# A change to a kernel

A Trainium2 kernel in raw Bass. Each change is traced through the code before it is run; then its result is given, and at the end why.

## The inputs

The reference program's inputs, by name, type and shape:

~~~text
x: float32 [50000, 128]
src: int32 [25000]
dst: int32 [25000]
edge_attr_128: float32 [25000, 128]
edge_type_8: int32 [25000]
edge_weight: float32 [25000]
L0_gnn_w1a: float32 [128, 64]
L0_gnn_b1a: float32 [64]
L0_gnn_w1b: float32 [64, 64]
L0_gnn_b1b: float32 [64]
L0_gnn_w2a: float32 [64, 256]
L0_gnn_b2a: float32 [256]
L0_gnn_w2b: float32 [256, 256]
L0_gnn_b2b: float32 [256]
L0_gnn_wl: float32 [256, 128]
L0_gnn_bl: float32 [128]
L1_gnn_bases: float32 [4, 128, 128]
L1_gnn_w_comp: float32 [8, 4]
L2_gnn_W: float32 [128, 128]
L2_gnn_bias: float32 [128]
L3_gnn_W: float32 [3, 128, 128]
L3_gnn_att_src: float32 [3, 128]
L3_gnn_att_dst: float32 [3, 128]
L3_gnn_W_e: float32 [3, 128, 128]
L3_gnn_att_edge: float32 [3, 128]
L3_gnn_bias: float32 [3, 128]
L3_gnn_ln_gamma: float32 [3, 128]
L3_gnn_ln_beta: float32 [3, 128]
~~~

## The kernel

This version passes the check below. Parts that the changes do not touch are left out, as marked.

~~~python
from contextlib import ExitStack
import numpy as np
import concourse.bass as bass
from concourse import mybir
F32 = mybir.dt.float32
I32 = mybir.dt.int32
BF16 = mybir.dt.bfloat16
ALU = mybir.AluOpType
ACT = mybir.ActivationFunctionType
AXX = mybir.AxisListType.X
N = 50000
E = 25000
D = 128
H = 64
CE = 127
G4 = 4
# ... lines 17 to 19 left out
AG = CHUNKS // G4
SLOTS = 128 * CHUNKS
GN = 128 * G4
DG = -(-N // GN)
NPAD = DG * GN
XW = D + 4
MW = D + 1
COPIES = 28
RE = 2 * CE
EPS = 1e-5
FAR = 1 << 17
BIG = 1e30
# ... lines 32 to 44 stand in the diff
    while n or a:
        w = None
        if own and len(plan) > 1:
            w = own.pop(0)
        elif pieces and at >= ready[pieces[0][0]]:
            w = pieces.pop(0)
# ... lines 51 to 57 stand in the diff
    return plan
def steps(eng, count, lag, step, first=1):
    full = (count - 1) // UN
# ... lines 61 to 65 left out
    for i in range(full * UN, count + lag):
        step(i // UN, i % UN)
def written_out(count, lag, step):
    for i in range(count + lag):
# ... lines 70 to 72 left out
def wait(eng, sem, value):
    if not isinstance(value, int) or value > 0:
        eng.wait_ge(sem, value)
class Chain:
    def __init__(self, eng, sem, per):
        self.eng, self.sem, self.per, self.j = eng, sem, per, per
# ... lines 79 to 85 left out
    def last(self, hold=None):
        if hold:
            hold(self.eng, (self.sem, self.n * self.per + self.j))
# ... lines 89 to 93 left out
class Net:
# ... lines 95 to 97 left out
    def scope(self, phase):
        ctx = ExitStack()
        nc = self.nc
        def sb(name, shape, dt=F32):
            return ctx.enter_context(nc.sbuf_tensor(f"{phase}_{name}", shape, dt))
        def ps(name, shape=(128, 512)):
            return ctx.enter_context(nc.psum_tensor(f"{phase}_{name}", list(shape), F32))
        sems = []
        def sem(name):
            sems.append(nc.alloc_semaphore(name=f"{phase}_{name}"))
            return sems[-1]
# ... lines 109 to 112 left out
        return ctx, sb, ps, sem
    def part(self, name):
        mem = ExitStack()
        nc = self.nc
        def sb(n, shape, dt=F32):
            return mem.enter_context(nc.sbuf_tensor(f"{name}_{n}", shape, dt))
        def ps(n, shape=(128, 512)):
            return mem.enter_context(nc.psum_tensor(f"{name}_{n}", list(shape), F32))
        return mem, sb, ps
    def allocate(self, ctx):
# ... lines 123 to 126 left out
        def sb(name, shape, dt=F32):
            return ctx.enter_context(nc.sbuf_tensor(name, shape, dt))
        def dram(name, rows, width, dt=F32):
            return nc.dram_tensor(name, (rows, width), dt, kind="Internal").ap()
        self.ident = sb("ident", [128, 128])
# ... lines 132 to 145 left out
        self.wx = sb("wx", [D, 3, XW])
        self.bet = sb("bet", [128, D]); self.wgam = sb("wgam", [D, D]); self.mean_col = sb("mean_col", [D, 1])
        self.cxt = sb("cxt", [D, 3]); self.ca = sb("ca", [128, 3])
        self.goes = sb("goes", [ROWP, 256]); self.pre = sb("pre", [ROWP, 256]); self.flag_goes = sb("flag_goes", [1, ROWP])
        self.eps = sb("eps", [128, 1])
# ... lines 151 to 153 left out
        self.th = [dram(f"t_gat{l}", SLOTS + NPAD, XW) for l in range(3)]
# ... lines 155 to 162 left out
    def allocate_early(self, ctx):
        nc = self.nc
        def sb(name, shape, dt=F32):
            return ctx.enter_context(nc.sbuf_tensor(name, shape, dt))
# ... lines 167 to 185 left out
        self.wg = sb("wg", [D, D])
# ... lines 187 to 189 left out
    def hold(self, eng, *waits):
        waits = [(sem, v if isinstance(v, int) else eng.to_reg(v)) for sem, v in waits]
        eng.wait_ge(self.begun, 1)
        for sem, value in waits:
            wait(eng, sem, value)
    def slots(self, t, k, u, lag=0):
        v = t[0:SLOTS, :].rearrange("(p c) f -> p c f", p=128)
        return v[:, bass.ds((UN * k + u - lag) * G4, G4), :]
    def nodes(self, t, k, u, lag=0, base=SLOTS):
        v = t[base:base + NPAD, :].rearrange("(g p j) f -> g p j f", p=128, j=G4)
        return v[bass.ds(UN * k + u - lag, 1), :, :, :].rearrange("g p j f -> p (g j) f")
    def weights_parts(self, sb, ps, sem):
# ... lines 202 to 208 left out
        p_t = ps("p_t"); p_w = ps("p_w"); p_c = ps("p_c"); p_x = ps("p_x"); mean2 = sb("mean2", [128, 6]); even = sem("even")
        loaded, ready, folded, turned, kept, made = (
            sem("w_loaded"), sem("ready"), sem("folded"), sem("w_turned"), sem("kept"), sem("made"))
# ... lines 212 to 245 left out
        def fill(pool):
            nc.gpsimd.memset(self.ident[:], 0.0).then_inc(ready, 1)
            nc.gpsimd.memset(ones[:], 1.0).then_inc(ready, 1)
            nc.gpsimd.memset(self.eps[:], EPS).then_inc(ready, 1)
            nc.gpsimd.memset(spread[:, 3, :], 0.0).then_inc(zeroed, 1)
            nc.gpsimd.memset(begin[:], 0.0).then_inc(self.begun, 1)
            pool.wait_ge(ready, 3)
            nc.gpsimd.affine_select(out=self.ident[:], in_=self.ident[:], compare_op=ALU.not_equal,
                                    fill=1.0, base=0, pattern=[[-1, 128]],
                                    channel_multiplier=1).then_inc(ready, 1)
            nc.gpsimd.iota(self.iota[:], pattern=[[1, 128]], base=0, channel_multiplier=0,
                           allow_small_or_imprecise_dtypes=True).then_inc(ready, 1)
        def fold(dve):
# ... lines 259 to 261 left out
            dve.wait_ge(ready, 5)
            for n, (w, v) in enumerate(((wraw, asr), (wraw, adr), (we, aer))):
                nc.vector.tensor_tensor(prod[:, n], w[:], v[:], ALU.mult).then_inc(folded, 1)
            nc.vector.memset(self.wx[:], 0.0).then_inc(folded, 1)
            nc.vector.memset(self.cx[:], 0.0).then_inc(folded, 1)
            dve.wait_ge(folded, 5)
            nc.vector.tensor_copy(self.wx[:, :, 0:D], wraw[:]).then_inc(folded, 1)
            nc.vector.tensor_reduce(self.wx[:, :, D], prod[:, 0], AXX, ALU.add).then_inc(folded, 1)
            nc.vector.tensor_reduce(self.wx[:, :, D + 2], prod[:, 1], AXX, ALU.add).then_inc(folded, 1)
# ... lines 271 to 276 left out
            nc.vector.tensor_copy(w2bt[:].rearrange("p a b -> p (a b)"), p_t[:]).then_inc(kept, 1)
            nc.vector.tensor_reduce(mean2[:, 0:1], p_x[:, 3 * D:4 * D], AXX, ALU.add).then_inc(even, 1)
# ... lines 279 to 283 left out
            nc.vector.tensor_scalar(self.wg[:], p_x[:, 3 * D:4 * D], mean2[:, 0:1], None, ALU.subtract).then_inc(kept, 1)
            nc.vector.tensor_scalar(self.bg[:], self.bg[:], mean2[:, 1:2], None, ALU.subtract).then_inc(even, 1)
            nc.vector.tensor_tensor(self.bases[:], self.bases[:], self.over(mean2[:, 2:6], D), ALU.subtract).then_inc(even, 1)
            nc.vector.memset(self.mean_col[:], 1.0 / D).then_inc(kept, 1)
            nc.vector.tensor_scalar(self.wgam[:], self.ident[:], -1.0 / D, gcol[:, 2:3], ALU.add, ALU.mult).then_inc(kept, 1)
# ... lines 289 to 291 left out
            nc.vector.tensor_copy(self.cx[:, 1:3, :], p_c[:, 0:2 * XW].rearrange("p (a b) -> p a b", a=2)).then_inc(kept, 1)
# ... lines 293 to 298 left out
            nc.vector.tensor_reduce(mean[:, 0, :], self.wx[:, :, 0:D], AXX, ALU.add).then_inc(kept, 1)
# ... lines 300 to 306 left out
            over = lambda n: mean[:, n, :].rearrange("p (l o) -> p l o", o=1).to_broadcast([128, 3, D])
# ... lines 308 to 337 left out
    def segments_parts(self, sb, ps, sem):
# ... lines 339 to 400 left out
        def find(dve):
# ... lines 402 to 418 left out
            at = lambda t: halves(t[:])[:, :, 1:128]
# ... lines 420 to 484 left out
    def phase_start(self):
        nc = self.nc
        ctx, sb, ps, sem = self.scope("st")
        with ctx:
            w_load, w_store, w_fill, w_fold, w_turn, ready = self.weights_parts(sb, ps, sem)
# ... lines 490 to 519 left out
    def ring_rows(self, rounds, group):
        if isinstance(group, int) and group == AG - 1:
            return 16 * (G4 * (rounds - 1) + len(self.filled(group)))
        return 16 * G4 * rounds
# ... lines 524 to 580 left out
    def norm_apply(self, out, rows, rs, nb, tiles=range(G4)):
        for j in tiles:
            last = self.nc.scalar.activation(out[:, j, :], rows[:, j, :], ACT.Identity,
                                             bias=nb[:, j:j + 1], scale=rs[:, j:j + 1])
# ... lines 585 to 587 left out
    def dense_part(self, block, sem, pool_program):
        nc, a = self.nc, self.a
        mem, sb, ps = self.part("de")
        with mem:
# ... lines 592 to 600 left out
            p_x, p_a, p_b, p_o = (ps(n) for n in ("p_x", "p_a", "p_b", "p_o"))
            p_c = ps("p_c", (128, 2, 512))
            p_h = ps("p_h", (128, 2, 512))
# ... lines 604 to 808 left out
    def select_group(self, m, k, u, lag, weight=None, tiles=range(G4)):
# ... lines 810 to 841 left out
        for w, sem in enumerate(sems):
# ... lines 843 to 848 left out
    def gin1_part(self, block, sem, xs, arrived, turned, taken):
        nc, a = self.nc, self.a
        mem, sb, ps = self.part("g1")
        with mem:
            fl = sb("fl", [128, UN, GN], BF16)
            at = sb("at", [D, 2, GN]); rt = sb("rt", [D, 2, GN]); ha = sb("ha", [H, GN]);
# ... lines 855 to 858 left out
            p_t = ps("p_t", (128, 2, 512)); p_x, p_r, p_a, p_b, p_h = (
                ps(n) for n in ("p_x", "p_r", "p_a", "p_b", "p_h"))
# ... lines 861 to 979 left out
                        nc.vector.tensor_tensor_scan(at[:, w], fl[:, v], p_t[:, w], first, ALU.mult, ALU.add).then_inc(s["dve_s"], 1)
# ... lines 981 to 1006 left out
    def phase_dense_gin1(self):
        nc = self.nc
        ctx, sb, ps, sem = self.scope("dg")
        with ctx:
            ring = sb("g_ring", [128, UN, G4, MW])
# ... lines 1012 to 1016 left out
    def phase_gin2(self):
        nc = self.nc
        ctx, sb, ps, sem = self.scope("g2")
        with ctx:
            ring = sb("ring", [128, UN, G4, H]); xd = sb("xd", [128, UN, G4, D]); fl = sb("fl", [128, UN, GN], BF16)
            at = sb("at", [H, 2, GN]); rt = sb("rt", [H, 2, GN])
# ... lines 1023 to 1025 left out
            p_t = ps("p_t", (128, 2, 512))
            p_c0, p_c1 = (ps(n) for n in ("p_c0", "p_c1")); p_o = ps("p_o", (128, 2, 512))
            garr = [sem(f"garr{u}") for u in range(UN)]
# ... lines 1029 to 1126 left out
            def _(act):
                def step(k, u):
                    i = UN * k + u
                    def rectify(t):
                        if live(k, u, 3, AG):
                            act.wait_ge(s["pe_c"], 2 * (i - 3) + t + 1)
                            wait(act, s["pe_o"], i - 4)
                            nc.scalar.activation(hh[:, (u - 3) % 2, t, :], (p_c0, p_c1)[t][:], ACT.Relu,
                                                 bias=self.b2a[:, t:t + 1]).then_inc(s["act_c"], 1)
# ... lines 1136 to 1157 left out
            def _(dve):
# ... lines 1159 to 1213 left out
                def step(k, u):
# ... lines 1215 to 1230 left out
                    if live(k, u, 1, AG):
# ... lines 1232 to 1240 left out
                        nc.vector.tensor_tensor_scan(at[:, w], fl[0:H, f], p_t[0:H, w], start, ALU.mult, ALU.add).then_inc(s["dve_s"], 1)
                    if live(k, u, 2, AG):
                        dve.wait_ge(s["dve_s"], i - 1)
                        wait(dve, s["pe_c"], 2 * (i - 3))
                        nc.vector.tensor_tensor(rt[:, u % 2], self.hidden(i - 2), at[:, u % 2], ALU.add).then_inc(s["dve_r"], 1)
# ... lines 1246 to 1258 left out
    def phase_rgcn(self):
        nc = self.nc
        ctx, sb, ps, sem = self.scope("rg")
        with ctx:
            ring = sb("ring", [128, UN, G4, D]); x1 = sb("x1", [128, UN, G4, D])
# ... lines 1264 to 1267 left out
            p_t = ps("p_t"); p_b = [ps(f"p_b{j}") for j in range(G4)]; p_s = [ps(f"p_s{w}") for w in range(2)]
            garr = [sem(f"garr{u}") for u in range(UN)]
# ... lines 1270 to 1298 left out
            def _(pe):
                def step(k, u):
# ... lines 1301 to 1319 left out
                    if live(k, u, 0, AG):
                        pe.wait_ge(garr[u], self.ring_rows(k + 1, i))
# ... lines 1322 to 1334 left out
            def _(act):
                def step(k, u):
# ... lines 1337 to 1375 left out
                    if live(k, u, 6, AG):
# ... lines 1377 to 1379 left out
                        nc.scalar.activation(sd[:, w], ss[:, w], ACT.Sqrt, bias=self.eps[:], scale=1.0 / D).then_inc(s["act_sd"], 1)
# ... lines 1381 to 1383 left out
                    if live(k, u, 0, AG):
                        act.wait_ge(s["pe_t"], i + 1)
                        wait(act, s["pe_b"], (i - 1) * G4)
                        nc.scalar.activation(gt[:, u % 2, :], p_t[:], ACT.Copy).then_inc(s["act_t"], 1)
                    norm((0, 1))
                    carry(3)
                    if live(k, u, 5, AG):
# ... lines 1391 to 1393 left out
                        nc.scalar.activation(sq[:, w % 2], r[:, w], ACT.Square).then_inc(s["act_sq"], 1)
# ... lines 1395 to 1398 left out
            def _(dve):
                parts = Chain(dve, sem("parts"), 4)
                def step(k, u):
# ... lines 1402 to 1433 left out
                    if live(k, u, 6, AG):
# ... lines 1435 to 1437 left out
                        nc.vector.reciprocal(rs[:, w], sd[:, w]).then_inc(s["dve_rs"], 1)
# ... lines 1439 to 1443 left out
                    if live(k, u, 8, AG):
# ... lines 1445 to 1448 left out
                        nc.vector.tensor_tensor(z[:, u % 2, 2:4, :], x2[:, w, 2:4, :], self.over(dis, D), ALU.mult).then_inc(s["dve_z"], 1)
# ... lines 1450 to 1455 left out
    def gat_rows(self, xt, p_h, layer, tiles=range(G4)):
# ... lines 1457 to 1460 left out
    def mean_squares(self, p_q, sq):
        for j in range(G4):
            last = self.nc.tensor.matmul(p_q[:, j:j + 1], sq[:, j * D:(j + 1) * D], self.mean_col[:], start=True, stop=True)
        return last
    def over(self, col, width):
        return col.rearrange("p (c o) -> p c o", o=1).to_broadcast([128, col.shape[1], width])
    def gat_rows_out(self, rows, p_h, inv=None, half=(0, 1)):
        for b in half:
# ... lines 1469 to 1471 left out
            else:
                last = self.nc.vector.tensor_tensor(rows[:, 2 * b:2 * b + 2, :], t, self.over(inv[:, 2 * b:2 * b + 2], XW), ALU.mult)
        return last
    def gat_att(self, rows, p_h, group, half=(0, 1)):
        for b in half:
            last = self.nc.vector.tensor_copy(self.att_s[:, bass.ds(group * G4 + 2 * b, 2), :],
                                              p_h[:, b, 0:2 * XW].rearrange("p (b f) -> p b f", b=2)[:, :, D:D + 3])
        return last
    def phase_gcn(self):
        nc = self.nc
        ctx, sb, ps, sem = self.scope("gc")
        with ctx:
            ring = sb("ring", [128, UN, G4, D]); x2 = sb("x2", [128, UN, G4, D]); fl = sb("fl", [128, UN, GN], BF16)
# ... lines 1485 to 1495 stand in the diff
            block = ctx.enter_context(nc.Block())
            @block.gpsimd
            def _(pool):
                for i in range(AG):
                    self.gather_group(pool, i, self.row4_i, self.t4, ring, D, garr, s["pe_t"])
            @block.sync
# ... lines 1502 to 1507 stand in the diff
                        sp.dma_start(fl[:, u], f).then_inc(arrivedf[u], 16)
                    if live(k, u, 1, AG):
                        w = (u - 1) % UN
                        wait(sp, s["dve_v"], i - 1 - UN + 1)
# ... lines 1512 to 1515 left out
                        sp.dma_start(self.slots(self.x3, k, u, 7), x3[:, w]).then_inc(outx[w], 16)
                    if live(k, u, 9, AG):
# ... lines 1518 to 1535 stand in the diff
                        for j in range(G4):
                            t = nc.tensor.transpose(p_x[:, j * D:(j + 1) * D], x3[:, (u - 7) % UN, j, :], self.ident[:])
# ... lines 1538 to 1552 stand in the diff
                def step(k, u):
                    i = UN * k + u
                    if live(k, u, 5, AG):
# ... lines 1556 to 1558 left out
                        nc.scalar.activation(sd[:, w], ss[:, w], ACT.Sqrt, bias=self.eps[:], scale=1.0 / D).then_inc(s["act_sd"], 1)
                    if live(k, u, 8, AG):
# ... lines 1561 to 1563 left out
                        for b in range(2):
                            last = nc.scalar.activation(h0[:, u % 2, 2 * b:2 * b + 2, :], p_h[:, b, 0:2 * XW].rearrange("p (b f) -> p b f", b=2), ACT.Copy)
                        last.then_inc(s["act_h"], 1)
                        act.wait_ge(s["act_h"], i - 7)
                        nc.scalar.activation(self.att_s[:, bass.ds((i - 8) * G4, G4), :], h0[:, u % 2, :, D:D + 3], ACT.Copy).then_inc(s["act_att"], 1)
                    if live(k, u, 7, AG):
                        act.wait_ge(s["pe_x"], i - 6)
                        wait(act, s["pe_h"], i - 7)
                        nc.scalar.activation(x3t[:], p_x[:], ACT.Copy).then_inc(s["act_x"], 1)
                    if live(k, u, 6, AG):
                        w = (u - 6) % UN
                        act.wait_ge(s["dve_rs"], i - 5)
                        self.stored(act, outx, k, u, 6)
                        wait(act, s["pe_x"], i - 6 - UN + 1)
                        for j in range(G4):
                            last = nc.scalar.activation(x3[:, w, j, :], v[:, w, j, :], ACT.Copy, scale=rs[:, w, j:j + 1])
                        last.then_inc(s["act_x3"], 1)
                    if live(k, u, 4, AG):
                        w = u % UN
# ... lines 1583 to 1588 stand in the diff
                def step(k, u):
                    i = UN * k + u
                    if live(k, u, 3, AG):
# ... lines 1592 to 1594 left out
                    if live(k, u, 3, AG):
                        w = (u - 3) % UN
                        dve.wait_ge(s["pe_g"], i - 2)
# ... lines 1598 to 1604 stand in the diff
                    if live(k, u, 1, AG):
                        f, w = (u - 1) % UN, (u - 1) % 2
                        dve.wait_ge(s["pe_t"], i)
                        dve.wait_ge(arrivedf[f], 16 * (k + (0 if u < 1 else 1)))
                        wait(dve, s["pe_g"], i - 2)
                        if isinstance(i, int) and i == 1:
                            start = 0.0
# ... lines 1612 to 1618 stand in the diff
                        wait(dve, s["act_x3"], i - 5 - UN + 1)
                        nc.vector.reciprocal(rs[:, w], sd[:, w]).then_inc(s["dve_rs"], 1)
                    if live(k, u, 4, AG):
                        w = u % UN
                        dve.wait_ge(s["act_sq"], i - 3)
                        wait(dve, s["act_sd"], i - 4 - UN + 1)
                        nc.vector.tensor_reduce(ss[:, w], sq[:, u % 2], AXX, ALU.add).then_inc(s["dve_ss"], 1)
                written_out(AG, 5, step)
    def phase_gat(self, layer):
# ... lines 1628 to 1634 stand in the diff
            nh = sb("nh", [128, UN, G4, XW]); nnt = sb("nnt", [D, 2, GN]); nsq = sb("nsq", [D, 2, GN])
            nsd = sb("nsd", [128, 2, G4]); ninv = sb("ninv", [128, 2, G4])
            ah = sb("ah", [128, UN, G4, XW]); fl = sb("fl", [128, UN, GN], BF16)
            tt = sb("tt", [D, NT, GN]); ant = sb("ant", [D, 2, GN]); asq = sb("asq", [D, 2, GN])
# ... lines 1639 to 1647 left out
            p_nt, p_at, p_q, p_w = ps("p_nt"), ps("p_at"), ps("p_q"), ps("p_w")
            p_nh = ps("p_nh", (128, 2, 512)); p_ah = ps("p_ah", (128, 2, 512))
            narr = [sem(f"narr{u}") for u in range(UN)]; aarr = [sem(f"aarr{u}") for u in range(UN)]; farr = [sem(f"farr{u}") for u in range(UN)]
            nout = [sem(f"nout{u}") for u in range(3)]; aout = [sem(f"aout{u}") for u in range(3)]
            got = [sem(f"got{b}") for b in range(len(batches))]
# ... lines 1653 to 1659 left out
            else:
                nhn = sb("nhn", [128, 3, G4, XW]); ahn = sb("ahn", [128, 3, G4, XW])
            pe_nt, act_nt, act_nq, pe_nq, pe_nh, dve_ninv, dve_nhn = (
                sem(n) for n in ("pe_nt", "act_nt", "act_nq", "pe_nq", "pe_nh", "dve_ninv", "dve_nhn"))
# ... lines 1664 to 1669 left out
            idp = self.ident[0:ROWP, 0:ROWP]
            halves = lambda x: x.rearrange("q (p j) -> q j p", j=2)
# ... lines 1672 to 1685 stand in the diff
            items = [x for tick in made for x in tick]
            place = {x: k for k, x in enumerate(items)}
# ... lines 1688 to 1693 left out
            last_rows = (N - (DG - 1) * GN) // G4
            batch_of = lambda g: [b for b, (r0, r1) in enumerate(batches) if 2 * r0 <= g * G4 < 2 * r1][0]
            block = ctx.enter_context(nc.Block())
            @block.gpsimd
            def _(pool):
# ... lines 1699 to 1702 left out
                if last_layer:
# ... lines 1704 to 1710 left out
                                in_=x[:, k % XR, j, :], in_offset=None, bounds_check=N - 1,
                                oob_is_err=False).then_inc(xput[k % XR], 16)
# ... lines 1713 to 1725 stand in the diff
                    wait(sp, dve_as, g - UN + 1)
                    flags = self.flags[g * GN:(g + 1) * GN].rearrange("(o n) -> o n", o=1).to_broadcast([128, GN])
                    sp.dma_start(fl[:, g % UN], flags).then_inc(farr[g % UN], 16)
                def sums(i):
                    if i + 2 < AG:
                        load(i + 2)
                    if 0 <= i - 4 < AG and not last_layer:
                        g = i - 4
                        sp.wait_ge(dve_ahn, g + 1)
                        sp.dma_start(self.slots(self.th[layer + 1], 0, g), ahn[:, g % 3]).then_inc(aout[g % 3], 16)
# ... lines 1736 to 1742 left out
                def result(k):
                    kind, g = items[k]
                    if kind == "n":
# ... lines 1746 to 1748 left out
                        sp.dma_start(t, x[0:min(128, (N - g * GN) // G4), k % XR]).then_inc(xout[k % XR], 16)
# ... lines 1750 to 1759 left out
                for t, (n, a, w) in enumerate(plan):
                    if n is not None:
                        nodes(n)
                    if a is not None:
                        sums(a)
                    if last_layer:
                        for k in produced(t):
                            after_item(k)
                if last_layer:
                    for k in range(len(items), len(items) + 6):
                        after_item(k)
                    for u in range(XR):
                        k = max(k for k in range(len(items)) if k % XR == u)
                        wait(sp, xout[u], sent[k])
# ... lines 1774 to 1792 stand in the diff
                        self.mean_squares(p_q, nsq[:, g % 2]).then_inc(pe_nq, 1)
                        pe.wait_ge(act_nt, g + 1)
                        if last_layer:
                            wait(pe, dve_y, place["n", g - 2] + 1 if g >= 2 else 0)
                            for j in range(G4):
                                t = nc.tensor.matmul(p_nh[:, g % 2, j * D:(j + 1) * D], nnt[:, g % 2, j * D:(j + 1) * D], self.wgam[:],
                                                     start=True, stop=True)
                            t.then_inc(pe_nh, 1)
                        else:
                            wait(pe, dve_nhn, g)
                            self.gat_rows(nnt[:, g % 2], p_nh, layer + 1).then_inc(pe_nh, 1)
                def sums(i):
# ... lines 1805 to 1811 left out
                    if 0 <= i - 3 < AG:
# ... lines 1813 to 1815 left out
                        self.mean_squares(p_q, asq[:, g % 2]).then_inc(pe_aq, 1)
# ... lines 1817 to 1823 left out
                        else:
                            wait(pe, dve_ahn, g)
                            self.gat_rows(ant[:, g % 2], p_ah, layer + 1).then_inc(pe_ah, 1)
# ... lines 1827 to 1882 left out
                for n, a, w in plan:
                    if n is not None:
                        nodes(n)
                    if a is not None:
                        sums(a)
                    if w is not None:
                        if w[0] is None:
                            own_weights(w[1])
                        else:
                            weights(*w)
            @block.scalar
# ... lines 1894 to 1906 stand in the diff
                        nc.scalar.activation(nsd[:, g % 2], p_q[:, 0:G4], ACT.Sqrt, bias=self.eps[:]).then_inc(act_sd, 1)
                def sums(i):
# ... lines 1909 to 1915 left out
                    if 0 <= i - 2 < AG:
# ... lines 1917 to 1919 left out
                        nc.scalar.activation(ant[:, g % 2], tt[:, g % NT], ACT.Identity, bias=bias).then_inc(act_at, 1)
                        nc.scalar.activation(asq[:, g % 2], tt[:, g % NT], ACT.Square, bias=bias).then_inc(act_aq, 1)
                    if 0 <= i - 3 < AG:
# ... lines 1923 to 1925 left out
                        nc.scalar.activation(asd[:, g % 2], p_q[:, 0:G4], ACT.Sqrt, bias=self.eps[:]).then_inc(act_sd, 1)
# ... lines 1927 to 1938 left out
                def root(k):
                    act.wait_ge(dve_ss, k + 1)
                    wait(act, dve_inv2, k - XR + 1)
                    nc.scalar.activation(sd2[:, k % XR], ssy[:, k % XR], ACT.Sqrt, bias=self.eps[:], scale=1.0 / D).then_inc(act_sd2, 1)
# ... lines 1943 to 1948 left out
                def square(k):
                    act.wait_ge(dve_y, k + 1)
                    wait(act, dve_ss, k - 1)
                    nc.scalar.activation(sqy[:, k % 2], x[:, k % XR], ACT.Square).then_inc(act_qy, 1)
                def after_item(k):
                    for lag, work in ((1, square), (3, root), (5, result)):
                        if 0 <= k - lag < len(items):
                            work(k - lag)
# ... lines 1957 to 1963 stand in the diff
                        if last_layer and 0 <= a - 3 < AG:
                            after_item(place["a", a - 3])
                    if w is not None and w[0] is not None:
                        weights(*w)
                if last_layer:
# ... lines 1969 to 1971 left out
            def _(dve):
# ... lines 1973 to 1986 left out
                def result(k):
# ... lines 1988 to 1990 left out
                    nc.vector.reciprocal(inv2[:, u], sd2[:, u]).then_inc(dve_inv2, 1)
                    if items[k][0] == "n":
                        dve.wait_ge(dve_inv2, k + 1)
                        nc.vector.tensor_tensor(x[:, u, 2:4, :], x[:, u, 2:4, :], self.over(inv2[:, u, 2:4], D), ALU.mult).then_inc(dve_res, 1)
                def row_sum(k):
                    dve.wait_ge(act_qy, k + 1)
# ... lines 1997 to 2003 stand in the diff
                            wait(dve, dve_y, place["n", g - 2] + 1 if g >= 2 else 0)
                            nc.vector.reciprocal(ninv[:, g % 2], nsd[:, g % 2]).then_inc(dve_ninv, 1)
                            dve.wait_ge(pe_nh, g + 1)
                            dve.wait_ge(dve_ninv, g + 1)
                            row_update(place["n", g], p_nh[:, g % 2], ninv[:, g % 2])
                            return
                        wait(dve, dve_nhn, g - 1)
                        nc.vector.reciprocal(ninv[:, g % 2], nsd[:, g % 2]).then_inc(dve_ninv, 1)
                        dve.wait_ge(pe_nh, g + 1)
                        wait(dve, nout[g % 3], 16 * (g // 3))
                        dve.wait_ge(dve_ninv, g + 1)
                        self.gat_rows_out(nhn[:, g % 3], p_nh, ninv[:, g % 2]).then_inc(dve_nhn, 1)
                def sums(i):
                    if 0 <= i - 1 < AG:
# ... lines 2018 to 2031 left out
                        nc.vector.tensor_tensor_scan(tt[:, g % NT], fl[:, g % UN], p_at[:], first, ALU.mult, ALU.add).then_inc(dve_as, 1)
# ... lines 2033 to 2040 left out
                    if 0 <= i - 3 < AG:
                        g = i - 3
                        dve.wait_ge(act_sd, roots["a", g])
                        if last_layer:
                            wait(dve, dve_y, place["a", g - 2] + 1 if g >= 2 else 0)
                            nc.vector.reciprocal(ainv[:, g % 2], asd[:, g % 2]).then_inc(dve_ainv, 1)
# ... lines 2047 to 2051 left out
                        nc.vector.reciprocal(ainv[:, g % 2], asd[:, g % 2]).then_inc(dve_ainv, 1)
# ... lines 2053 to 2057 left out
                def own_weights(part):
                    if part == 0:
# ... lines 2060 to 2072 left out
                        nc.vector.tensor_tensor(own[:], own[:], self.deg[:, :, 1 + layer], ALU.add).then_inc(dve_k, 1)
# ... lines 2074 to 2087 left out
                    if part == 3:
# ... lines 2089 to 2092 left out
                        nc.vector.scalar_tensor_tensor(out=base[:], in0=fill[:], scalar=self.ca[0:ROWP, layer:layer + 1],
                                                       in1=self.edge_t[:, layer], op0=ALU.add, op1=ALU.add).then_inc(dve_k, 1)
# ... lines 2095 to 2172 left out
                def after_item(k):
                    for lag, work in ((2, row_sum), (4, result)):
                        if 0 <= k - lag < len(items):
                            work(k - lag)
                for t, (n, a, w) in enumerate(plan):
                    if w is not None:
                        if w[0] is None:
                            own_weights(w[1])
                        else:
# ... lines 2182 to 2188 stand in the diff
                        if last_layer and 0 <= a - 3 < AG:
                            after_item(place["a", a - 3])
                if last_layer:
                    for k in range(len(items), len(items) + 4):
                        after_item(k)
def resnorm_gnn(nc, args, out):
    net = Net(nc, args, out)
    with ExitStack() as ctx:
        net.allocate(ctx)
        with ExitStack() as early:
            net.allocate_early(early)
# ... lines 2200 to 2204 left out
        for layer in range(3):
# ... lines 2206 to 2235 left out
~~~

## The check

Each version is built for the chip and then run in the instruction-level simulator with its race detector on. The run must end, and the outputs must be finite and agree with the reference within bounds. A version can fail by a data race, a semaphore race, a deadlock, NaN or inf, wrong values, a read of memory that it has not written, or a refusal by the build. The simulator fills memory that was never written with NaN and refuses most reads of bytes that still belong to an earlier tile. The race detector takes semaphore waits and drains, with what follows from them, as order. Queue order serves between TensorE's matmuls and transposes, except in the row-tile case below; on another engine it does not order a compute instruction's write after an earlier compute instruction's read, whatever the distance. It also counts as data races, when nothing orders them, two engines on one PSUM bank and 32-partition quadrant, reads included; two matmuls from different row tiles of one tiling mode into one bank and quadrant; and two Pool instructions in which different Q7 cores both read or both write the same 16 partitions, the cores being counted from each operand's start partition. A wait on an engine's compute instruction covers its earlier compute instructions. Most reads of SBUF or PSUM bytes last written under another tensor's name are refused, padding included.

## Change 1, to the kernel above

~~~diff
--- before.py
+++ after.py
@@ -32,13 +32,14 @@
 UN = 4
 FIRST = 24
 EVERY = 5
+EARLY = 24
 XR = 10
 BATCHES = ((0, 32), (32, 64), (64, ROWP))
 LAST_BATCHES = ((0, ROWP),)
 PLAN = BATCHES, (96, 190, 290), 2.6, 2.6
 LAST_PLAN = LAST_BATCHES, (280,), 3.4, 5.0
-def gat_plan(batches, ready, node_time, sum_time):
-    n, a = list(range(DG + 4)), list(range(AG + 6))
+def gat_plan(batches, ready, node_time, sum_time, groups=DG):
+    n, a = list(range(groups + 4)), list(range(AG + 6))
     pieces = [(b, part) for b in range(len(batches)) for part in range(9 if b else 8)]
     own = [(None, part) for part in range(4)]
     plan, at, open_to = [], 0.0, 0
@@ -51,7 +52,7 @@
         i = a.pop(0) if a and (a[0] < open_to or open_to == AG) else None
         plan.append((n.pop(0) if n else None, i, w))
         at += node_time * (plan[-1][0] is not None) + sum_time * (i is not None)
-        if not n and i is None:
+        if pieces and not n and i is None:
             at = max(at, ready[pieces[0][0]])
         if w is not None and w[1] == (8 if w[0] else 7):
             open_to = 2 * batches[w[0]][1] // G4
@@ -1485,11 +1486,19 @@
             at = sb("at", [D, 2, GN]); v = sb("v", [128, UN, G4, D]); sq = sb("sq", [128, 2, G4, D])
             x3 = sb("x3", [128, UN, G4, D]); x3t = sb("x3t", [D, GN]); h0 = sb("h0", [128, 2, G4, XW])
             ss = sb("ss", [128, UN, G4]); sd = sb("sd", [128, UN, G4]); rs = sb("rs", [128, UN, G4])
-            p_t = ps("p_t", (128, 2, 512)); p_g = ps("p_g", (128, 2, 512)); p_x = ps("p_x"); p_h = ps("p_h", (128, 2, 512))
+            nh = sb("nh", [128, G4, XW]); nnt = sb("nnt", [D, GN]); nsq = sb("nsq", [D, GN])
+            nsd = sb("nsd", [128, G4]); ninv = sb("ninv", [128, G4]); nhn = sb("nhn", [128, G4, XW])
+            p_nt, p_n, p_q = ps("p_nt"), ps("p_n"), ps("p_q")
+            p_t = ps("p_t"); p_g = ps("p_g"); p_x = ps("p_x"); p_h = ps("p_h", (128, 2, 512))
             garr = [sem(f"garr{u}") for u in range(UN)]
             arrived = [sem(f"arrived{u}") for u in range(UN)]
             arrivedf = [sem(f"arrivedf{u}") for u in range(UN)]
             outx = [sem(f"outx_{u}") for u in range(UN)]; outh = [sem(f"outh_{u}") for u in range(2)]
+            narr, nout = sem("narr"), sem("nout")
+            pe_nt, act_nt, act_nq, pe_nq, act_nsd, dve_ninv, pe_n, dve_n = (
+                sem(n) for n in ("pe_nt", "act_nt", "act_nq", "pe_nq", "act_nsd", "dve_ninv", "pe_n", "dve_n"))
+            pairs = p_n[:, 0:2 * XW].rearrange("p (j f) -> p j f", j=2)
+            early = lambda i, lag: [(i - lag) // 2] if i >= lag and (i - lag) % 2 == 0 and (i - lag) // 2 < EARLY else []
             names = ("pe_t", "dve_s", "pe_g", "dve_b", "dve_v", "act_sq", "dve_ss", "act_sd", "dve_rs", "act_x3",
                      "pe_x", "act_x", "pe_h", "act_h", "act_att")
             s = {n: sem(n) for n in names}
@@ -1502,6 +1511,9 @@
             def _(sp):
                 def step(k, u):
                     i = UN * k + u
+                    for g in early(i, 1):
+                        wait(sp, pe_nt, g)
+                        sp.dma_start(nh[:], self.nodes(self.th[0], 0, g)).then_inc(narr, 16)
                     if live(k, u, 0, AG):
                         wait(sp, s["dve_s"], i - UN + 1)
                         f = self.flags[bass.ds(i * GN, GN)].rearrange("(o n) -> o n", o=1).to_broadcast([128, GN])
@@ -1518,18 +1530,26 @@
                         w = (u - 9) % 2
                         sp.wait_ge(s["act_h"], i - 8)
                         sp.dma_start(self.slots(self.th[0], k, u, 9), h0[:, w]).then_inc(outh[w], 16)
+                    for g in early(i, 6):
+                        sp.wait_ge(dve_n, 2 * g + 2)
+                        sp.dma_start(self.nodes(self.th[1], 0, g), nhn[:]).then_inc(nout, 16)
                 written_out(AG, 9, step)
                 self.all_stored(sp, outx, AG)
                 self.all_stored(sp, outh, AG)
+                sp.wait_ge(nout, 16 * EARLY)
             @block.tensor
             def _(pe):
+                def early_rows(tiles):
+                    for j in tiles:
+                        t = nc.tensor.matmul(p_n[:, (j % 2) * XW:(j % 2 + 1) * XW], nnt[:, j * D:(j + 1) * D], self.wx[:, 1, :], start=True, stop=True)
+                    return t
                 def step(k, u):
                     i = UN * k + u
                     if live(k, u, 1, AG):
                         f, w = (u - 1) % UN, (u - 1) % 2
-                        self.hold(pe, (garr[f], self.ring_rows(k + (0 if u < 1 else 1), i - 1)), (s["dve_s"], i - 2))
+                        self.hold(pe, (garr[f], self.ring_rows(k + (0 if u < 1 else 1), i - 1)), (s["dve_s"], i - 1))
                         for j in range(G4):
-                            t = nc.tensor.transpose(p_t[:, w, j * D:(j + 1) * D], ring[:, f, j, :], self.ident[:])
+                            t = nc.tensor.transpose(p_t[:, j * D:(j + 1) * D], ring[:, f, j, :], self.ident[:])
                         t.then_inc(s["pe_t"], 1)
                     if live(k, u, 7, AG):
                         self.hold(pe, (s["act_x3"], i - 6), (s["act_x"], i - 7))
@@ -1538,15 +1558,31 @@
                         t.then_inc(s["pe_x"], 1)
                     if live(k, u, 2, AG):
                         pe.wait_ge(s["dve_s"], i - 1)
-                        wait(pe, s["dve_v"], i - 3)
+                        wait(pe, s["dve_v"], i - 2)
                         for j in range(G4):
-                            t = nc.tensor.matmul(p_g[:, u % 2, j * D:(j + 1) * D], at[:, u % 2, j * D:(j + 1) * D], self.wg[:],
+                            t = nc.tensor.matmul(p_g[:, j * D:(j + 1) * D], at[:, u % 2, j * D:(j + 1) * D], self.wg[:],
                                                  start=True, stop=True)
                         t.then_inc(s["pe_g"], 1)
+                    for g in early(i, 5):
+                        pe.wait_ge(dve_n, 2 * g + 1)
+                        early_rows((2, 3)).then_inc(pe_n, 1)
                     if live(k, u, 7, AG):
                         pe.wait_ge(s["act_x"], i - 6)
                         wait(pe, s["act_h"], i - 7)
                         self.gat_rows(x3t, p_h, 0).then_inc(s["pe_h"], 1)
+                    for g in early(i, 3):
+                        pe.wait_ge(act_nq, g + 1)
+                        wait(pe, act_nsd, g)
+                        self.mean_squares(p_q, nsq).then_inc(pe_nq, 1)
+                        pe.wait_ge(act_nt, g + 1)
+                        wait(pe, dve_n, 2 * g)
+                        early_rows((0, 1)).then_inc(pe_n, 1)
+                    for g in early(i, 2):
+                        pe.wait_ge(narr, 16 * (g + 1))
+                        wait(pe, act_nq, g)
+                        for j in range(G4):
+                            t = nc.tensor.transpose(p_nt[:, j * D:(j + 1) * D], nh[:, j, 0:D], self.ident[:])
+                        t.then_inc(pe_nt, 1)
                 written_out(AG, 7, step)
             @block.scalar
             def _(act):
@@ -1583,6 +1619,15 @@
                         act.wait_ge(s["dve_v"], i - 3)
                         wait(act, s["dve_ss"], i - 5)
                         nc.scalar.activation(sq[:, u % 2], v[:, w], ACT.Square).then_inc(s["act_sq"], 1)
+                    for g in early(i, 4):
+                        act.wait_ge(pe_nq, g + 1)
+                        wait(act, dve_ninv, g)
+                        nc.scalar.activation(nsd[:], p_q[:, 0:G4], ACT.Sqrt, bias=self.eps[:]).then_inc(act_nsd, 1)
+                    for g in early(i, 3):
+                        act.wait_ge(pe_nt, g + 1)
+                        wait(act, pe_n, 2 * g)
+                        nc.scalar.activation(nnt[:], p_nt[:], ACT.Identity, bias=self.cxt[:, 0:1]).then_inc(act_nt, 1)
+                        nc.scalar.activation(nsq[:], p_nt[:], ACT.Square, bias=self.cxt[:, 0:1]).then_inc(act_nq, 1)
                 written_out(AG, 8, step)
             @block.vector
             def _(dve):
@@ -1598,7 +1643,7 @@
                         wait(dve, s["act_x3"], i - 3 - UN + 1)
                         self.hold(dve, (s["dve_b"], i - 2))
                         for j in range(G4):
-                            last = nc.vector.scalar_tensor_tensor(out=v[:, w, j, :], in0=p_g[:, w % 2, j * D:(j + 1) * D],
+                            last = nc.vector.scalar_tensor_tensor(out=v[:, w, j, :], in0=p_g[:, j * D:(j + 1) * D],
                                                                   scalar=self.dis[:, bass.ds((i - 3) * G4 + j, 1)],
                                                                   in1=x2[:, w, j, :], op0=ALU.mult, op1=ALU.add)
                         last.then_inc(s["dve_v"], 1)
@@ -1612,7 +1657,18 @@
                         else:
                             self.hold(dve, (s["dve_s"], i - 1))
                             start = at[:, u % 2, GN - 1:GN]
-                        nc.vector.tensor_tensor_scan(at[:, w], fl[:, f], p_t[:, w], start, ALU.mult, ALU.add).then_inc(s["dve_s"], 1)
+                        nc.vector.tensor_tensor_scan(at[:, w], fl[:, f], p_t[:], start, ALU.mult, ALU.add).then_inc(s["dve_s"], 1)
+                    for g in early(i, 5):
+                        dve.wait_ge(act_nsd, g + 1)
+                        wait(dve, dve_n, 2 * g)
+                        nc.vector.reciprocal(ninv[:], nsd[:]).then_inc(dve_ninv, 1)
+                        dve.wait_ge(pe_n, 2 * g + 1)
+                        wait(dve, nout, 16 * g)
+                        dve.wait_ge(dve_ninv, g + 1)
+                        nc.vector.tensor_tensor(nhn[:, 0:2, :], pairs, self.over(ninv[:, 0:2], XW), ALU.mult).then_inc(dve_n, 1)
+                    for g in early(i, 6):
+                        dve.wait_ge(pe_n, 2 * g + 2)
+                        nc.vector.tensor_tensor(nhn[:, 2:4, :], pairs, self.over(ninv[:, 2:4], XW), ALU.mult).then_inc(dve_n, 1)
                     if live(k, u, 5, AG):
                         w = (u - 5) % UN
                         dve.wait_ge(s["act_sd"], i - 4)
@@ -1628,7 +1684,9 @@
         nc = self.nc
         last_layer = layer == 2
         batches = LAST_BATCHES if last_layer else BATCHES
-        plan = gat_plan(*LAST_PLAN) if last_layer else gat_plan(*PLAN)
+        early = EARLY if layer == 0 else 0
+        ND = DG - early
+        plan = gat_plan(*(LAST_PLAN if last_layer else PLAN), ND)
         NT = 2 if last_layer else 3
         ctx, sb, ps, sem = self.scope(f"t{layer}")
         with ctx:
@@ -1672,14 +1730,14 @@
             msg = lambda c: self.msgs[:, c, 0:D]
             roots = {}
             for n, a, w in plan:
-                if n is not None and 0 <= n - 2 < DG:
+                if n is not None and 0 <= n - 2 < ND:
                     roots["n", n - 2] = len(roots) + 1
                 if a is not None and 0 <= a - 3 < AG:
                     roots["a", a - 3] = len(roots) + 1
             made = []
             for n, a, w in plan:
                 made.append([])
-                if n is not None and 0 <= n - 2 < DG:
+                if n is not None and 0 <= n - 2 < ND:
                     made[-1].append(("n", n - 2))
                 if a is not None and 0 <= a - 3 < AG:
                     made[-1].append(("a", a - 3))
@@ -1713,13 +1771,13 @@
             @block.sync
             def _(sp):
                 def nodes(i):
-                    if i < DG:
+                    if i < ND:
                         wait(sp, pe_nt, i - UN + 1)
-                        sp.dma_start(nh[:, i % UN], self.nodes(self.th[layer], 0, i)).then_inc(narr[i % UN], 16)
-                    if 0 <= i - 4 < DG and not last_layer:
+                        sp.dma_start(nh[:, i % UN], self.nodes(self.th[layer], 0, early + i)).then_inc(narr[i % UN], 16)
+                    if 0 <= i - 4 < ND and not last_layer:
                         g = i - 4
                         sp.wait_ge(dve_nhn, g + 1)
-                        sp.dma_start(self.nodes(self.th[layer + 1], 0, g), nhn[:, g % 3]).then_inc(nout[g % 3], 16)
+                        sp.dma_start(self.nodes(self.th[layer + 1], 0, early + g), nhn[:, g % 3]).then_inc(nout[g % 3], 16)
                 def load(g):
                     wait(sp, dve_aw, g - UN + 1)
                     sp.dma_start(ah[:, g % UN], self.slots(self.th[layer], 0, g)).then_inc(aarr[g % UN], 16)
@@ -1774,19 +1832,19 @@
                         wait(sp, xput[u], put[k])
                 else:
                     for u in range(3):
-                        sp.wait_ge(nout[u], 16 * ((DG - u + 2) // 3))
+                        sp.wait_ge(nout[u], 16 * ((ND - u + 2) // 3))
                         sp.wait_ge(aout[u], 16 * ((AG - u + 2) // 3))
             @block.tensor
             def _(pe):
                 def nodes(i):
-                    if 0 <= i - 1 < DG:
+                    if 0 <= i - 1 < ND:
                         g = i - 1
                         pe.wait_ge(narr[g % UN], 16 * (g // UN + 1))
                         wait(pe, act_nq, g)
                         for j in range(G4):
                             t = nc.tensor.transpose(p_nt[:, j * D:(j + 1) * D], nh[:, g % UN, j, 0:D], self.ident[:])
                         t.then_inc(pe_nt, 1)
-                    if 0 <= i - 2 < DG:
+                    if 0 <= i - 2 < ND:
                         g = i - 2
                         pe.wait_ge(act_nq, g + 1)
                         wait(pe, act_sd, roots["n", g] - 1)
@@ -1894,13 +1952,13 @@
             def _(act):
                 bias = self.cxt[:, layer:layer + 1]
                 def nodes(i):
-                    if 0 <= i - 1 < DG:
+                    if 0 <= i - 1 < ND:
                         g = i - 1
                         act.wait_ge(pe_nt, g + 1)
                         wait(act, pe_nh, g - 1)
                         nc.scalar.activation(nnt[:, g % 2], p_nt[:], ACT.Identity, bias=bias).then_inc(act_nt, 1)
                         nc.scalar.activation(nsq[:, g % 2], p_nt[:], ACT.Square, bias=bias).then_inc(act_nq, 1)
-                    if 0 <= i - 2 < DG:
+                    if 0 <= i - 2 < ND:
                         g = i - 2
                         act.wait_ge(pe_nq, g + 1)
                         wait(act, dve_ninv, g - 1)
@@ -1957,7 +2015,7 @@
                 for t, (n, a, w) in enumerate(plan):
                     if n is not None:
                         nodes(n)
-                        if last_layer and 0 <= n - 2 < DG:
+                        if last_layer and 0 <= n - 2 < ND:
                             after_item(place["n", n - 2])
                     if a is not None:
                         sums(a)
@@ -1997,7 +2055,7 @@
                     wait(dve, act_sd2, k - XR + 1)
                     nc.vector.tensor_reduce(ssy[:, k % XR], sqy[:, k % 2], AXX, ALU.add).then_inc(dve_ss, 1)
                 def nodes(i):
-                    if 0 <= i - 2 < DG:
+                    if 0 <= i - 2 < ND:
                         g = i - 2
                         dve.wait_ge(act_sd, roots["n", g])
                         if last_layer:
@@ -2182,7 +2240,7 @@
                             weights(*w)
                     if n is not None:
                         nodes(n)
-                        if last_layer and 0 <= n - 2 < DG:
+                        if last_layer and 0 <= n - 2 < ND:
                             after_item(place["n", n - 2])
                     if a is not None:
                         sums(a)
~~~

### Trace

1. Hunks in order.
- Constants: `EARLY = 24`.
- `gat_plan` gains `groups=DG`, and its `at` bump gains a `pieces and` guard.
- `phase_gcn` allocation: SBUF `nh`, `nnt`, `nsq`, `nsd`, `ninv`, `nhn`; PSUM `p_nt`, `p_n`, `p_q`; `p_t` and `p_g` drop from two banks to one; semaphores `narr`, `nout`, `pe_nt`, `act_nt`, `act_nq`, `pe_nq`, `act_nsd`, `dve_ninv`, `pe_n`, `dve_n`.
- GCN sync: loads of `th[0]` nodes (lag 1), stores to `th[1]` nodes (lag 6), final wait on `nout`.
- GCN tensor: tighter waits `dve_s, i - 1` and `dve_v, i - 2`; early work at lags 5, 3, 2.
- GCN scalar: early work at lags 4 and 3, after everything else in the step.
- GCN vector: single-bank reads; early work at lags 5 and 6, placed after the lag-1 scan.
- `phase_gat`: `DG` becomes `ND`, DMA indices shift by `early`.

2. Plan. DG = ceil(50000/512) = 98, so ND is 74 in layer 0 and 98 otherwise. `gat_plan(*(LAST_PLAN if last_layer else PLAN), ND)` fills five positional parameters. Could the shorter node list index an empty `pieces`? The guard `if pieces and not n and i is None` closes that.

3. PSUM space. `p_nt`, `p_n`, `p_q`, `p_t`, `p_g`, `p_x` take one bank each and `p_h` two: 8 banks, which is exactly what the Trainium skill gives per partition. Widths: `p_n` uses 2·132 = 264 fp32 of 512, so each pair fits. SBUF grows by about 8.2 KiB per partition, while `phase_gat` opens larger sets; the full total cannot be formed from the printed lines.

4. Single-bank `p_t` and `p_g`. PE step i transposes group i-1 after `dve_s >= i-1`, so the scan of group i-2 is done. PE step i writes `p_g` for group i-2 after `dve_v >= i-2`, so group i-3 has been read. DVE does group i-3 in its step i, at lag 3, waiting for `pe_g >= i-2`, which PE step i-1 supplies. Both reuses are ordered, and this pair forms no cycle.

5. Is each early buffer protected?
- `nh`: the load waits `pe_nt >= g`, so transposes of g-1 are done.
- `p_nt`: transposes wait `act_nq >= g`, which covers both ScalarE reads.
- `nnt`, `nsq`: rewritten after `pe_n >= 2g`, past all matmuls of g-1.
- `p_q`: `act_nsd >= g`.
- `nsd`: `dve_ninv >= g`.
- `ninv`: `dve_n >= 2g`.
- `nhn`: `nout >= 16g`.
- `p_n`: the first pair of g waits `dve_n >= 2g`; the second pair waits `dve_n >= 2g+1`.

No missing order appears among the printed accesses. The writers of the `th[0]` node rows and of `cxt` are in left-out lines.

6. Do the waits have increments that can be reached? The steps are placed by `early(i, lag)`: group g runs at i = 2g + lag. For g = 0:
- SP step 1 loads.
- PE step 2 transposes.
- ACT step 3 writes `nnt`, `nsq`.
- PE step 3 does `mean_squares` and rows (0,1), giving `pe_n` = 1; its `wait(pe, dve_n, 0)` is empty.
- ACT step 4 takes the root.
- DVE step 5 multiplies the first pair, giving `dve_n` = 1.
- PE step 5 does rows (2,3) after `dve_n >= 1`, giving `pe_n` = 2.
- DVE step 6 multiplies the second pair, giving `dve_n` = 2.
- SP step 6 stores.

7. Group g = 1 on PE: lag 3 puts it at PE step 5, in the same step as group 0's lag 5. PE step 5 in order:
- lag 1, transposes of group 4: `pe_t` = 5.
- lag 7 is not live yet.
- lag 2, group 3: needs `dve_s >= 4` (DVE step 4) and `dve_v >= 3` (DVE step 5, lag 3); `pe_g` = 4.
- early lag 5, g = 0: needs `dve_n >= 1`.
- early lag 3, g = 1: `pe.wait_ge(act_nq, 2)`, `wait(pe, act_nsd, 1)`, `mean_squares`, `pe.wait_ge(act_nt, 2)`, then `wait(pe, dve_n, 2 * g)`, which is `dve_n >= 2`.

ACT step 5 early lag 3 needs `pe_nt >= 2` (PE step 4) and `pe_n >= 2` (PE step 5 early lag 5), so `act_nq` reaches 2 and PE arrives at the wait for `dve_n >= 2`.

8. Who raises `dve_n` to 2? Only the instruction under `early(i, 6)` for g = 0, in DVE step 6. That step's order is lag 3, lag 1, then early 5 and early 6. The lag-3 part needs `pe_g >= 4`, which PE step 5 has given. The lag-1 part then executes `dve.wait_ge(s["pe_t"], i)` with i = 6. `pe_t` counts one per PE step from step 1, so 6 arrives only in PE step 6.

9. Question: can PE reach step 6? PE is in program order at step 5's `wait(pe, dve_n, 2)`, and the lag-1 transposes of step 6 come behind it on the same queue. So PE waits for `dve_n` = 2 with `pe_t` = 5, and DVE waits for `pe_t` = 6 with `dve_n` = 1. No other engine increments either semaphore. The Trainium skill gives TensorE a pull-ahead of LDWEIGHTS only; matmuls stay in program order, so the transposes cannot overtake the wait.

10. Is the cycle dependent on left-out code? `written_out` and `live` bodies are not printed in full, but both engines call `written_out(AG, ..., step)` with `i = UN * k + u`, and both lag-1 branches use `live(k, u, 1, AG)`. The constant i == 1 test and the list-valued `early` need plain consecutive integers. Group 5 is live for any AG above 5; with batches up to `ROWP > 64`, AG is well above that. The general form is the same: PE step 2g+3 needs DVE step 2g+4's late part, which needs PE step 2g+4's first part. g = 1 meets it first.

11. Remaining places in `phase_gat`. Final waits `16 * ((ND - u + 2) // 3)` give 25, 25, 24 for ND = 74, summing to 74. `early + i` covers rows 24 to 97, and GCN would cover 0 to 23. `roots` and `made` use `ND` throughout, and `place` follows from `made`. Nothing here fails on the printed lines.

12. Weighing. The buffers are guarded and the PSUM just fits, so no earlier refusal or race is seen. The `p_n` guard at PE step 5 closes a circle with the scan's `pe_t` wait at DVE step 6, on every schedule. The forecast is a hang in `phase_gcn` at its fifth and sixth steps, before any output is written.

Verdict before the run: it deadlocks (chance of passing: 4 in 100).

### Result

The version deadlocked.

~~~text
DeadlockException: Deadlock detected!
simulate(): machine quiescent with 19 timeline(s) still parked — deadlock:
  Core 0: PE waits for DVE, DVE waits for PE.
  The program has branches, so an instruction said to be still to come may never run.
  Core 0: PE is stuck at I-19385 (Matmult, kernel.py:1544): gc_dve_n (Sem130) is 1 and must be >= 2. DVE I-22428 (TensorTensor, kernel.py:1671) would add 1, but comes 3 instructions after I-22424, where DVE is stuck; 46 more instructions would add to it.
  Core 0: DVE is stuck at I-22424
~~~

## Trying a fix

Steps 8 and 9 found it. PE's parked Matmult, with `dve_n` 1 of 2, is `early_rows((0, 1))` at `g = 1`. I-22424, where DVE is stuck, is likely the lag-1 scan waiting for `pe_t`; I-22428 is the late multiply behind it, so that block must precede the lag-1 part.

~~~diff
--- before.py
+++ after.py
@@ -1648,4 +1648,7 @@
                                                                   in1=x2[:, w, j, :], op0=ALU.mult, op1=ALU.add)
                         last.then_inc(s["dve_v"], 1)
+                    for g in early(i, 6):
+                        dve.wait_ge(pe_n, 2 * g + 2)
+                        nc.vector.tensor_tensor(nhn[:, 2:4, :], pairs, self.over(ninv[:, 2:4], XW), ALU.mult).then_inc(dve_n, 1)
                     if live(k, u, 1, AG):
                         f, w = (u - 1) % UN, (u - 1) % 2
@@ -1667,7 +1670,4 @@
                         dve.wait_ge(dve_ninv, g + 1)
                         nc.vector.tensor_tensor(nhn[:, 0:2, :], pairs, self.over(ninv[:, 0:2], XW), ALU.mult).then_inc(dve_n, 1)
-                    for g in early(i, 6):
-                        dve.wait_ge(pe_n, 2 * g + 2)
-                        nc.vector.tensor_tensor(nhn[:, 2:4, :], pairs, self.over(ninv[:, 2:4], XW), ALU.mult).then_inc(dve_n, 1)
                     if live(k, u, 5, AG):
                         w = (u - 5) % UN
~~~

In DVE step 6 the moved block needs only `pe_n` 2 and the lag-3 part's `pe_g` 4, both given in PE step 5 before its parked wait. DVE's step 5 tail needs ScalarE work ahead of the early blocks. The multiplies keep their order, so counts and buffer guards stand, and no space is added. Left-out waits in the step and the never-reached `phase_gat` with 74 node groups remain the risks. Chance of passing: 85 in 100.

The patched version passed the check.

The pass bears out the order given: the second multiply, now ahead of the lag-1 part, frees PE. It does not name the semaphore DVE was stuck on, which the try rightly marks as likely, and the patched version was not run on a chip. The patch cures the fault and keeps every early stage. It gives up only the scan's place ahead of that multiply, so the scan now queues behind its `pe_n` wait.

## Why change 1 failed

An increment counts as reachable only if nothing ahead of it on its own queue waits for something behind the waiter. Before the change there was no `dve_n`, and the tensor waits whose code is printed asked at step i for DVE work of step i or earlier. The new `wait(pe, dve_n, 2 * g)` asks for work of the next DVE step, and there the scan's `pe_t` wait stood ahead of that work and needed transposes behind PE's wait.

A chip would hang too. The code supplies the circular waits, and the Trainium skill, in its pages on PSUM and TensorE, says that MATMULs keep program order and that VectorE's queue is strict FIFO.

The trace in hindsight. The verdict before the run was right. Steps 7 to 9 decided it, and the message confirms PE's wait and the value 1; 1 done, 1 pending and 46 more make 48, two for each of 24 groups. It leaves DVE's blocking semaphore unnamed.

Step 10 rested on left-out lines, among them the body of `live` and the last line of `written_out`. Step 3 left the SBUF total open; the program was built, which settles that. The clean verdicts of steps 5 and 11 on ordering past the hang were not reached by the failing run. The patched version supports them: it leaves `phase_gat` and the early buffers' waits as they were, and moves only the second multiply with its wait.

To carry over. When side work is interleaved into a software pipeline at fixed lags, write for each cross-engine wait the step and the place within it that raises the semaphore, then check that nothing ahead of that increment waits, directly or through another engine, on something behind the waiter in its own queue.
